# A change to a kernel

A Trainium2 kernel in raw Bass. Each change is traced through the code before it is run; then its result is given, and at the end why.

## The inputs

From the reference program:

~~~python
kernel_name = 'mk_seq_postln_d1_jaxref_r4_68da40'
~~~

The reference program's inputs, by name, type and shape:

~~~text
L0_attn_x: float32 [8, 2048, 256]
L0_attn_q_w: float32 [256, 256]
L0_attn_q_b: float32 [256]
L0_attn_k_w: float32 [256, 256]
L0_attn_k_b: float32 [256]
L0_attn_v_w: float32 [256, 256]
L0_attn_v_b: float32 [256]
L0_attn_conv_w: float32 [256, 1, 3]
L0_attn_conv_b: float32 [256]
L0_attn_out_w: float32 [256, 256]
L0_attn_out_b: float32 [256]
L0_ffn_ln_gamma: float32 [256]
L0_ffn_ln_beta: float32 [256]
L0_ffn_fc1_q: int32 [256, 1024]
L0_ffn_fc1_scales: float32 [2, 1024]
L0_ffn_fc1_bias: float32 [1024]
L0_ffn_fc2_q: int32 [1024, 256]
L0_ffn_fc2_scales: float32 [8, 256]
L0_ffn_fc2_bias: float32 [256]
~~~

## The kernel

This version passes the check below. Parts that the changes do not touch are left out, as marked.

~~~python
from contextlib import ExitStack
import concourse.bass as bass
from concourse import mybir
F32 = mybir.dt.float32
F32R = mybir.dt.float32r
I32 = mybir.dt.int32
ALU = mybir.AluOpType
ACT = mybir.ActivationFunctionType
AX = mybir.AxisListType
P = 128
B, N, C = 8, 2048, 256
H, D = 16, 16
NK = N // 2
F = 1024
QB = 512
NB = B * N // QB
BPB = N // QB
CC = C // P
FC = F // P
TT = QB // P
KB = QB // 2
KT = NK // P
G = 4
HG = H // G
KMAX = 3 * D
VC = 2 * D
# ... lines 27 to 30 left out
NCOLS = B1_C + FC
OB_R, B2_R, S1_R, S2_R = 0, C, 2 * C, 2 * C + CC * F
NROWS = S2_R + FC * C
def build_layer(nc, x, wq_t, wk_t, wv_t, wo_t, w1_q, w2_q, cols, rows, out):
    x_blk = x.rearrange("(n t p) c -> n p t c", t=TT, p=P)
    out_blk = out.rearrange("(n t p) c -> n p t c", t=TT, p=P)
    scratch = lambda name, shape: nc.dram_tensor(name, shape, F32, kind="Internal").ap()
    q_hi_d, q_lo_d = scratch("q_hi_d", [NB, C, QB]), scratch("q_lo_d", [NB, C, QB])
    k_hi_d, k_lo_d = scratch("k_hi_d", [B, C, NK]), scratch("k_lo_d", [B, C, NK])
    v_d = scratch("v_d", [B, NK, H * VC])
    o_d = scratch("o_d", [NB, H, VC, QB])
    rden_d = scratch("rden_d", [NB, H, QB])
    with ExitStack() as whole:
        keep = lambda name, shape, dt=F32: whole.enter_context(nc.sbuf_tensor(name, shape, dt))
        col = keep("col", [P, NCOLS])
        ident = keep("ident", [P, P])
        wo = keep("wo", [P, CC, C])
        w1_hi, w1_lo = keep("w1_hi", [P, CC, F], F32R), keep("w1_lo", [P, CC, F], F32R)
        w2_hi, w2_lo = keep("w2_hi", [P, FC, C], F32R), keep("w2_lo", [P, FC, C], F32R)
        b1, b1_half = keep("b1", [P, FC]), keep("b1_half", [P, FC])
        ob = keep("ob", [P, TT, C])
        b2_half = keep("b2_half", [P, TT, C])
        qb_scaled = keep("qb_scaled", [P, CC])
        minus_half = keep("minus_half", [P, TT])
        wq, wk, wv = (keep(n, [P, CC, C]) for n in ("wq", "wk", "wv"))
# ... lines 56 to 59 left out
def stage(nc):
    ctx = ExitStack()
    sb = lambda name, shape, dt=F32: ctx.enter_context(nc.sbuf_tensor(name, shape, dt))
    ps = lambda name, shape: ctx.enter_context(nc.psum_tensor(name, shape, F32))
    sem = lambda name: ctx.enter_context(nc.semaphore(name))
    return ctx, sb, ps, sem
def setup(nc, e):
    col, ident, wo, b1, b1_half, ob, b2_half = (e[k] for k in ("col", "ident", "wo", "b1", "b1_half", "ob", "b2_half"))
    w1_hi, w1_lo, w2_hi, w2_lo, qb_scaled, minus_half = (
        e[k] for k in ("w1_hi", "w1_lo", "w2_hi", "w2_lo", "qb_scaled", "minus_half"))
    ctx, sb, ps, sem = stage(nc)
    with ctx:
        row = sb("row", [1, NROWS])
        w1_int, w2_int = sb("w1_int", [P, CC, F], I32), sb("w2_int", [P, FC, C], I32)
        w1_f, w2_f = sb("w1_f", [P, CC, F]), sb("w2_f", [P, FC, C])
        w1_g = sb("w1_g", [P, CC, F])
        ones, half, quarter = sb("ones", [P, P]), sb("half", [1, P]), sb("quarter", [1, P])
        vb_wide = sb("vb_wide", [P, CC, P])
        scale_ps = [ps(f"scale_ps{i}", [P, 512]) for i in range(2)]
        ob_ps, b2_ps, b1_ps = ps("ob_ps", [P, C]), ps("b2_ps", [P, C]), ps("b1_ps", [P, FC])
        loaded, consts, masked = sem("loaded"), sem("consts"), sem("masked")
        scale_up, scale_used, dve_step = sem("scale_up"), sem("scale_used"), sem("dve_step")
        vb_up, w1_up, bias_up = sem("vb_up"), sem("w1_up"), sem("bias_up")
        loads = [(col[:, :], e["cols"]), (row[:, :], e["rows"]), (wo[:, :, :], e["wo_t"]),
# ... lines 84 to 86 left out
        NS = (CC * F + FC * C) // 512
# ... lines 88 to 99 left out
        def _(pool):
            pool.memset(ident[:, :], 0.0).then_inc(masked, 1)
            pool.memset(ones[:, :], 1.0).then_inc(consts, 1)
            pool.memset(half[:, :], 0.5).then_inc(consts, 1)
# ... lines 104 to 109 left out
        def _(pe):
# ... lines 111 to 119 left out
            for c in range(CC):
                pe.matmul(ob_ps[:, :], vb_wide[:, c, :], wo[:, c, :], start=c == 0, stop=False)
            pe.matmul(ob_ps[:, :], ones[0:1, :], row[:, OB_R:OB_R + C], start=False, stop=True).then_inc(bias_up, 1)
            pe.matmul(b2_ps[:, :], half[:, :], row[:, B2_R:B2_R + C], start=True, stop=True).then_inc(bias_up, 1)
            pe.wait_ge(w1_up, W1S)
            for f in range(FC):
                for c in range(CC):
                    last = pe.matmul(b1_ps[:, f:f + 1], w1_f[:, c, f * P:(f + 1) * P], col[:, BE_C + c:BE_C + c + 1],
                                     start=c == 0, stop=c == CC - 1)
            last.then_inc(bias_up, 1)
        @block.vector
        def _(dve):
            dve.wait_ge(consts, 4)
            dve.wait_ge(loaded, all_loaded)
            for c in range(CC):
                dve.tensor_scalar(vb_wide[:, c, :], ones[:, :], col[:, VB_C + c:VB_C + c + 1], None,
                                  ALU.mult).then_inc(vb_up, 1)
            dve.tensor_scalar(qb_scaled[:, :], col[:, QB_C:QB_C + CC], float(D) ** -0.5, None, ALU.mult)
            steps = 0
            for i in range(NS):
                dve.wait_ge(scale_up, i + 1)
                if i < W1S:
                    c, at = divmod(512 * i, F)
                    cut = (slice(None), c, slice(at, at + 512))
                    ints, full, hi, lo = w1_int[cut], w1_f[cut], w1_hi[cut], w1_lo[cut]
                    scales = scale_ps[i % 2][:, :]
                else:
                    k = 2 * (i - W1S)
                    cut = (slice(None), slice(k, k + 2), slice(None))
                    ints, full, hi, lo = w2_int[cut], w2_f[cut], w2_hi[cut], w2_lo[cut]
                    scales = scale_ps[i % 2][:, :].rearrange("p (a n) -> p a n", a=2)
                deq = dve.scalar_tensor_tensor(out=full, in0=ints, scalar=-128.0, in1=scales, op0=ALU.add, op1=ALU.mult)
                deq.then_inc(scale_used, 1)
                dve.wait_ge(scale_used, i + 1)
                if i < W1S:
                    dve.sem_inc(w1_up, 1)
                    g = w1_g[cut]
                    dve.tensor_scalar(g, full, col[:, GA_C + c:GA_C + c + 1], None, ALU.mult).then_inc(dve_step, 1)
# ... lines 158 to 163 left out
                dve.tensor_tensor(lo, full, hi.bitcast(F32), ALU.subtract)
            dve.wait_ge(bias_up, 3)
            for t in range(TT):
                dve.tensor_copy(ob[:, t, :], ob_ps[:, :])
                dve.tensor_copy(b2_half[:, t, :], b2_ps[:, :])
            dve.tensor_tensor(b1[:, :], b1_ps[:, :], col[:, B1_C:B1_C + FC], ALU.add).then_inc(dve_step, 1)
            dve.wait_ge(dve_step, steps + 1)
            dve.tensor_scalar(b1_half[:, :], b1[:, :], 0.5, None, ALU.mult)
def project(nc, e):
    x_blk, col, ident, wq, wk, wv, qb_scaled = (e[k] for k in ("x_blk", "col", "ident", "wq", "wk", "wv", "qb_scaled"))
    q_hi_d, q_lo_d, k_hi_d, k_lo_d, v_d = (e[k] for k in ("q_hi_d", "q_lo_d", "k_hi_d", "k_lo_d", "v_d"))
    ctx, sb, ps, sem = stage(nc)
    with ctx:
        two = range(2)
        x_in = [sb(f"x_in{i}", [P, TT, C]) for i in two]
        x_t = [sb(f"x_t{i}", [P, CC, QB + 1]) for i in two]
        conv = [sb(f"conv{i}", [P, CC, KB]) for i in two]
        acc = [sb(f"acc{i}", [P, CC, KB]) for i in two]
        q_f = [sb(f"q_f{i}", [P, CC, QB]) for i in two]
        q_hi = [sb(f"q_hi{i}", [P, CC, QB], F32R) for i in two]
        q_lo = [sb(f"q_lo{i}", [P, CC, QB], F32R) for i in two]
# ... lines 185 to 187 left out
        v_f = [sb(f"v_f{i}", [P, KB // P, H, VC]) for i in two]
        xt_ps = [ps(f"xt_ps{c}", [P, QB]) for c in range(CC)]
        q_ps = [ps(f"q_ps{c}", [P, QB]) for c in range(CC)]
        k_ps, v_ps = ps("k_ps", [P, CC, KB]), ps("v_ps", [P, KB // P, C])
        x_loaded = [sem(f"x_loaded{i}") for i in two]
        stored = [sem(f"stored{i}") for i in two]
        turned, xt_up, edge_up, acc_up, conv_up = (sem(n) for n in ("turned", "xt_up", "edge_up", "acc_up", "conv_up"))
        q_mm, k_mm, v_mm = sem("q_mm"), sem("k_mm"), sem("v_mm")
        q_up, k_up, v_up = sem("q_up"), sem("k_up"), sem("v_up")
        hi_up, lo_up, ones_up = sem("hi_up"), sem("lo_up"), sem("ones_up")
        begun = sem("sp_begun1")
# ... lines 199 to 201 left out
        def _(sp):
            def load(m, j):
                sp.wait_ge(turned, CC * (m + 1))
                sp.wait_ge(begun, 1)
                sp.dma_start(x_in[j % 2][:, :, :], x_blk[m]).then_inc(x_loaded[j % 2], 16)
            def store(b, j):
                m, i = BPB * b + j, j % 2
                sp.wait_ge(lo_up, 2 * m + 3)
                sp.wait_ge(begun, 1)
                sp.wait_ge(v_up, m + 2)
                sp.wait_ge(begun, 1)
                by_row = lambda a: a.rearrange("(c p) n -> p c n", p=P)
                sp.dma_start(by_row(q_hi_d[m]), q_hi[i][:, :, :].bitcast(F32)).then_inc(stored[i], 16)
                sp.dma_start(by_row(q_lo_d[m]), q_lo[i][:, :, :].bitcast(F32)).then_inc(stored[i], 16)
                keys = slice(j * KB, (j + 1) * KB)
                sp.dma_start(by_row(k_hi_d[b])[:, :, keys], k_hi[i][:, :, :].bitcast(F32)).then_inc(stored[i], 16)
                sp.dma_start(by_row(k_lo_d[b])[:, :, keys], k_lo[i][:, :, :].bitcast(F32)).then_inc(stored[i], 16)
                sp.dma_start(by_row(v_d[b][keys, :]), v_f[i][:, :, :, :].rearrange("p t h c -> p t (h c)"))\
                    .then_inc(stored[i], 16)
            sp.sem_inc(begun, 1)
            for given in (edge_up, q_mm, lo_up, conv_up, v_mm, k_up, v_up, *stored):
                sp.sem_inc(given, 1)
            sp.sem_inc(turned, CC * 2)
            load(0, 0)
            with sp.Fori(0, B - 1) as b:
                for j in range(BPB):
                    load(BPB * b + j + 1, j + 1)
                    store(b, j)
            for j in range(BPB):
                if j + 1 < BPB:
                    load(BPB * (B - 1) + j + 1, j + 1)
                store(B - 1, j)
            for i in two:
                sp.wait_ge(stored[i], 1 + ST * NB // 2)
        @block.tensor
        def _(pe):
            with pe.Fori(0, B) as b:
                for j in range(BPB):
                    m, i = BPB * b + j, j % 2
                    pe.wait_ge(x_loaded[i], 16 * (BPB // 2) * b + 16 * (j // 2 + 1))
                    for c in range(CC):
                        pe.wait_ge(xt_up, CC * m + c - CC + 1 + CC)
                        for t in range(TT):
                            last = pe.transpose(xt_ps[c][:, t * P:(t + 1) * P], x_in[i][:, t, c * P:(c + 1) * P],
                                                ident[:, :])
                        last.then_inc(turned, 1)
                    pe.wait_ge(xt_up, CC * m + 2 * CC)
                    for h in range(CC):
                        pe.wait_ge(q_up, CC * m + h + 1)
                        for c in range(CC):
                            last = pe.matmul(q_ps[h][:, :], wq[:, c, h * P:(h + 1) * P], x_t[i][:, c, 1:QB + 1],
                                             start=c == 0, stop=c == CC - 1)
                        last.then_inc(q_mm, 1)
                    pe.wait_ge(conv_up, 1 + CC * m + CC)
                    pe.wait_ge(k_up, 1 + CC * m)
                    for h in range(CC):
                        for c in range(CC):
                            last = pe.matmul(k_ps[:, h, :], wk[:, c, h * P:(h + 1) * P], conv[i][:, c, :],
                                             start=c == 0, stop=c == CC - 1)
                    last.then_inc(k_mm, 1)
                    pe.wait_ge(v_up, 1 + m)
                    for t in range(KB // P):
                        for c in range(CC):
                            last = pe.matmul(v_ps[:, t, :], conv[i][:, c, t * P:(t + 1) * P], wv[:, c, :],
                                             start=c == 0, stop=c == CC - 1)
                    last.then_inc(v_mm, 1)
        @block.scalar
        def _(act):
            act.sem_inc(xt_up, CC)
            act.sem_inc(q_up, CC)
            act.wait_ge(ones_up, 2)
            with act.Fori(0, B) as b:
                for j in range(BPB):
# ... lines 275 to 278 left out
                    for c in range(CC):
                        act.wait_ge(turned, CC * m + c + 1 + 2 * CC)
                        nc.scalar.activation(x_t[i][:, c, 1:QB + 1], xt_ps[c][:, :], ACT.Copy).then_inc(xt_up, 1)
                    act.wait_ge(lo_up, 1 + 2 * m)
                    for h in range(CC):
                        act.wait_ge(q_mm, 1 + CC * m + h + 1)
                        nc.scalar.activation(q_f[i][:, h, :], q_ps[h][:, :], ACT.Identity,
                                             bias=qb_scaled[:, h:h + 1], scale=float(D) ** -0.5).then_inc(q_up, 1)
                    act.wait_ge(k_mm, m + 1)
                    for h in range(CC):
                        nc.scalar.activation(k_f[i][:, h, :], k_ps[:, h, :], ACT.Identity,
                                             bias=col[:, KB_C + h:KB_C + h + 1]).then_inc(k_up, 1)
                    act.wait_ge(stored[i], 1 + before)
                    act.wait_ge(v_mm, 1 + m + 1)
                    nc.scalar.activation(v_f[i][:, :, :, 0:D], v_ps[:, :, :].rearrange("p t (h d) -> p t h d", h=H),
                                         ACT.Copy).then_inc(v_up, 1)
        @block.vector
        def _(dve):
            with dve.Fori(0, B) as b:
                for j in range(BPB):
# ... lines 299 to 303 left out
                    else:
                        dve.tensor_copy(x_t[i][:, :, 0:1], x_t[1 - i][:, :, QB:QB + 1]).then_inc(edge_up, 1)
# ... lines 306 to 309 left out
                    for c in range(CC):
                        dve.tensor_scalar(acc[0][:, c, :], x_t[i][:, c, 0:QB:2], w(c, 0), col[:, CB_C + c:CB_C + c + 1],
                                          ALU.mult, ALU.add).then_inc(acc_up, 1)
                    for c in range(CC):
                        dve.wait_ge(acc_up, 2 * CC * m + c + 1)
                        dve.scalar_tensor_tensor(out=acc[1][:, c, :], in0=x_t[i][:, c, 1:QB:2], scalar=w(c, 1),
                                                 in1=acc[0][:, c, :], op0=ALU.mult, op1=ALU.add).then_inc(acc_up, 1)
                    for c in range(CC):
                        dve.wait_ge(acc_up, 2 * CC * m + CC + c + 1)
                        dve.scalar_tensor_tensor(out=conv[i][:, c, :], in0=x_t[i][:, c, 2:QB + 1:2], scalar=w(c, 2),
                                                 in1=acc[1][:, c, :], op0=ALU.mult, op1=ALU.add).then_inc(conv_up, 1)
# ... lines 321 to 326 left out
        def _(pool):
            for i in two:
                pool.memset(v_f[i][:, :, :, :], 1.0).then_inc(ones_up, 1)
            with pool.Fori(0, B) as b:
                for j in range(BPB):
# ... lines 332 to 334 left out
                    pool.tensor_tensor(q_lo[i][:, :, :], q_f[i][:, :, :], q_hi[i][:, :, :].bitcast(F32),
                                       ALU.subtract).then_inc(lo_up, 1)
                    pool.wait_ge(hi_up, 2 * m + 2)
                    pool.tensor_tensor(k_lo[i][:, :, :], k_f[i][:, :, :], k_hi[i][:, :, :].bitcast(F32),
                                       ALU.subtract).then_inc(lo_up, 1)
def attention(nc, e):
    q_hi_d, q_lo_d, k_hi_d, k_lo_d, v_d, o_d, ident = (
        e[k] for k in ("q_hi_d", "q_lo_d", "k_hi_d", "k_lo_d", "v_d", "o_d", "ident"))
    ctx, sb, ps, sem = stage(nc)
    with ctx:
        two, groups = range(2), range(G)
        RING = 3
        q_s = [sb(f"q_s{g}", [P, HG, QB], F32R) for g in groups]
        k_s = [sb(f"k_s{g}", [P, 2, NK], F32R) for g in groups]
        v_s = [sb(f"v_s{g}", [P, KT, HG, VC]) for g in groups]
        probs = [sb(f"probs{i}", [P, HG, QB]) for i in two]
        half_max = [sb(f"half_max{i}", [P, TT * HG, 2]) for i in two]
        neg_max = [sb(f"neg_max{i}", [P, TT * HG]) for i in two]
        max_row = [sb(f"max_row{i}", [HG, QB], F32R) for i in two]
        o_sb = [sb(f"o_sb{i}", [P, QB]) for i in two]
        score_ps = [ps(f"score_ps{i}", [P, 2, QB]) for i in two]
        spare_ps = [ps(f"spare_ps{i}", [P, QB]) for i in range(RING)]
        pv_ps = ps("pv_ps", [P, QB])
        q_loaded = [sem(f"q_loaded{g}") for g in groups]
        kv_loaded = [sem(f"kv_loaded{g}") for g in groups]
        m_loaded = [sem(f"m_loaded{g}") for g in groups]
        o_stored = [sem(f"o_stored{i}") for i in two]
        first_mm, first_used, maxed, turned, row_up = (
            sem(n) for n in ("first_mm", "first_used", "maxed", "max_turned", "row_up"))
        scored, exped, pv_done, o_up, ones_up = (sem(n) for n in ("scored", "exped", "pv_done", "o_up", "k_ones_up"))
        begun = sem("sp_begun2")
# ... lines 366 to 368 left out
        def bank(s, u):
            return spare_ps[(4 * s + u + (s - TURN - 1 + KT) // KT) % RING]
        assert (4 * STEPS + G) % RING == 0
        block = ctx.enter_context(nc.Block())
        @block.sync
        def _(sp):
            def load_q(n, g):
                for h in half_rows:
                    for r, src in enumerate((q_hi_d, q_hi_d, q_lo_d)):
# ... lines 378 to 380 left out
            def load_kv(b, g):
                for h in half_rows:
                    for r, src in enumerate((k_hi_d, k_lo_d, k_hi_d)):
# ... lines 384 to 413 left out
            sp.sem_inc(begun, 1)
            for given in (*o_stored, *m_loaded, o_up, row_up):
                sp.sem_inc(given, 1)
# ... lines 417 to 423 left out
            with sp.Fori(0, B - 1) as b:
# ... lines 425 to 428 left out
            for i in two:
                sp.wait_ge(o_stored[i], 1 + OS * NB * G // 2)
# ... lines 431 to 435 left out
        def _(pe):
            def first(n, part, u):
                g, r = part // KT % G, part % KT
                n1 = n + part // STEPS
# ... lines 440 to 442 left out
                s = part - LEAD
                if s % KT == TURN + 1 and u == RING - 1 and s > TURN - KT:
                    pe.wait_ge(row_up, 1 + G * n + (s - TURN - 1 + KT) // KT + 1)
                else:
                    near = s % KT == TURN + 1 and u < RING - 1
                    pe.wait_ge(first_used, 4 * (STEPS * n + part) + u + 1 + near)
# ... lines 449 to 451 left out
            def turn_max(n, s, more):
                g = (s - TURN) // KT + 1
                pe.wait_ge(maxed, G * n + g + 1)
                pe.wait_ge(first_used, 4 * STEPS * n + (4 * (s + LEAD) + 2 if more else 4 * STEPS) + RING)
                for t in range(TT):
                    last = pe.transpose(bank(s, 4)[0:HG, t * P:(t + 1) * P], neg_max[g % 2][:, t * HG:(t + 1) * HG],
                                        ident[:, :])
                last.then_inc(turned, 1)
            def scores(n, s, a):
# ... lines 461 to 465 left out
                for h in half_rows:
                    last = pe.matmul(score_ps[a][:, h, :], k_s[g][:, a, t * P:(t + 1) * P],
                                     q_s[g][:, 2 * a + h, :], start=True, stop=True)
                last.then_inc(scored, 1)
            def weigh(n, s):
# ... lines 471 to 474 left out
                for h in range(HG):
                    last = pe.matmul(pv_ps[h * VC:(h + 1) * VC, :], v_s[g][:, t, h, :], probs[s % 2][:, h, :],
                                     start=t == 0, stop=t == KT - 1)
                last.then_inc(pv_done, 1)
            def one_block(n, more):
                for s in range(STEPS):
                    ahead = more or s + LEAD < STEPS
                    follow = more or s + 1 < STEPS
# ... lines 483 to 495 left out
                    if s % KT == TURN and (more or s + KT < STEPS):
                        turn_max(n, s, more or s + LEAD < STEPS)
            pe.sem_inc(first_used, RING)
            pe.sem_inc(exped, 2)
            for part in range(LEAD):
                for u in range(4):
                    first(0, part, u)
                if part - LEAD == TURN - KT:
                    turn_max(0, part - LEAD, True)
            scores(0, 0, 0)
            scores(0, 0, 1)
            with pe.Fori(0, NB - 1) as n:
                one_block(n, True)
            one_block(NB - 1, False)
        @block.scalar
        def _(act):
            def exps(n, s):
                n, s = (n + 1, 0) if s == STEPS else (n, s)
                k = STEPS * n + s
                for a in range(2):
                    if a == 0:
                        act.wait_ge(pv_done, k + 1)
                    act.wait_ge(scored, 2 * k + a + 1)
                    nc.scalar.activation(probs[s % 2][:, 2 * a:2 * a + 2, :], score_ps[a][:, :, :], ACT.Exp)\
                        .then_inc(exped, 1)
            def one_block(n, more):
                for s in range(STEPS):
                    if more or s + 1 < STEPS:
                        exps(n, s + 1)
                    if s % KT == KT - 1:
                        g = s // KT
                        act.wait_ge(o_stored[g % 2], 1 + OS * 2 * n + OS * (g // 2))
                        act.wait_ge(pv_done, STEPS * n + s + 1 + 2)
                        nc.scalar.activation(o_sb[g % 2][:, :], pv_ps[:, :], ACT.Copy).then_inc(o_up, 1)
            act.sem_inc(pv_done, 2)
            exps(0, 0)
            with act.Fori(0, NB - 1) as n:
                one_block(n, True)
            one_block(NB - 1, False)
        @block.vector
        def _(dve):
            def maxima(n, part):
                g, r = part // KT % G, part % KT
                t, a = r // 2, r % 2
                for u in range(4):
                    h, keys = u % 2, u // 2
                    i = 4 * (STEPS * n + part) + u
                    dve.wait_ge(first_mm, i + 1)
                    c = t * HG + 2 * a + h
                    dve.reduce_max(half_max[g % 2][:, c, keys:keys + 1], bank(part - LEAD, u)[:, :], AX.X)\
                        .then_inc(first_used, 1)
                if r == KT - 1:
                    dve.wait_ge(first_used, 4 * (STEPS * n + part + 1) + RING)
                    dve.tensor_reduce(neg_max[g % 2][:, :], half_max[g % 2][:, :, :], AX.X, ALU.max, negate=True)\
                        .then_inc(maxed, 1)
            def rows(n, s):
                g = (s - TURN) // KT + 1
                n, g = (n + 1, 0) if g == G else (n, g)
                slot, full = (g - 2, n + 1) if g >= 2 else (g + 2, n)
                dve.wait_ge(m_loaded[slot], 1 + ML * full)
                dve.wait_ge(turned, G * n + g + 1)
                dve.tensor_copy(max_row[g % 2][:, :], bank(s, 4)[0:HG, :]).then_inc(row_up, 1)
            def one_block(n, more):
                for s in range(STEPS):
                    if more or s + LEAD < STEPS:
                        maxima(n, s + LEAD)
                    if s % KT == TURN and (more or s + KT < STEPS):
                        rows(n, s)
            for g in groups:
                dve.memset(k_s[g][2 * KMAX:P, :, :].bitcast(F32), 1.0).then_inc(ones_up, 1)
            for part in range(LEAD):
                maxima(0, part)
                if part - LEAD == TURN - KT:
                    rows(0, part - LEAD)
            with dve.Fori(0, NB - 1) as n:
                one_block(n, True)
            one_block(NB - 1, False)
def finish(nc, e):
    x_blk, out_blk, o_d, rden_d, ident, wo = (e[k] for k in ("x_blk", "out_blk", "o_d", "rden_d", "ident", "wo"))
    w1_hi, w1_lo, w2_hi, w2_lo, b1, b1_half, ob, b2_half, minus_half = (
        e[k] for k in ("w1_hi", "w1_lo", "w2_hi", "w2_lo", "b1", "b1_half", "ob", "b2_half", "minus_half"))
    ctx, sb, ps, sem = stage(nc)
# ... lines 578 to 600 stand in the diff
        rstd = [sb(f"rstd{i}", [P, TT]) for i in range(3)]
        proj_ps = [ps(f"proj_ps{i}", [P, 2, C]) for i in two]
# ... lines 603 to 612 stand in the diff
        x1_up, x1b_up, hid_up, ht_mm, hhi_up, hlo_up = (
            sem(n) for n in ("x1_up", "x1b_up", "hid_up", "ht_mm", "hhi_up", "hlo_up"))
        fc1_mm, pre_up, act_up, ahi_up, alo_up, fc2_mm, r3_up, y_up = (
            sem(n) for n in ("fc1_mm", "pre_up", "act_up", "ahi_up", "alo_up", "fc2_mm", "r3_up", "y_up"))
# ... lines 617 to 631 stand in the diff
                sp.dma_start(x_in[j][:, :, :], x_blk[n]).then_inc(in_loaded[j], 16)
                for c in range(CC):
                    heads = slice(c * P // D, (c + 1) * P // D)
# ... lines 635 to 679 stand in the diff
            def turn_hidden(n):
                pe.wait_ge(hid_up, TT * n + TT)
                pe.wait_ge(hlo_up, 1 + CC * n)
                for c in range(CC):
# ... lines 684 to 724 stand in the diff
                act.wait_ge(fc1_mm, 1 + FC * n)
# ... lines 726 to 745 stand in the diff
                for t in range(TT):
                    dve.bn_stats(stats[k][:, t, :], src[:, t, :]).then_inc(st[k], 1)
                dve.drain()
                for t in range(TT):
                    dve.bn_aggr(mv[k][:, t, :], stats[k][:, t, :]).then_inc(st[k], 1)
                dve.wait_ge(st[k], SN * n + 2 * TT)
                dve.tensor_scalar(var_e[k][:, :], mv[k][:, :, 1], EPS, None, ALU.add).then_inc(st[k], 1)
            def normalise(n, k, src, dst, up):
                dve.wait_ge(pw[k], n + 1)
# ... lines 755 to 839 stand in the diff
    import numpy as np
    import concourse.bacc as bacc
    from concourse.bass_utils import run_bass_kernel_spmd
    def by_channel(v):
        return np.asarray(v).reshape(-1, P).T
    conv_w = np.asarray(L0_attn_conv_w).reshape(CC, P, 3).transpose(1, 0, 2).reshape(P, 3 * CC)
    cols = np.concatenate([by_channel(v) for v in (L0_attn_q_b, L0_attn_k_b, L0_attn_v_b, L0_attn_conv_b,
                                                   L0_ffn_ln_gamma, L0_ffn_ln_beta)]
                          + [conv_w, by_channel(L0_ffn_fc1_bias)], axis=1)
    rows = np.concatenate([np.asarray(v).reshape(1, -1) for v in (L0_attn_out_b, L0_ffn_fc2_bias, L0_ffn_fc1_scales,
                                                                  L0_ffn_fc2_scales)], axis=1)
    arrays = {
        "x": np.asarray(L0_attn_x).reshape(B * N, C),
        "wq_t": np.asarray(L0_attn_q_w).T, "wk_t": np.asarray(L0_attn_k_w).T,
        "wv_t": np.asarray(L0_attn_v_w).T, "wo_t": np.asarray(L0_attn_out_w).T,
        "w1_q": np.asarray(L0_ffn_fc1_q), "w2_q": np.asarray(L0_ffn_fc2_q),
        "cols": cols, "rows": rows,
    }
    arrays = {k: np.ascontiguousarray(v) for k, v in arrays.items()}
    nc = bacc.Bacc("TRN2", target_bir_lowering=False, num_devices=1)
    args = {k: nc.dram_tensor(k + "_in", v.shape, mybir.dt.from_np(v.dtype), kind="ExternalInput").ap()
            for k, v in arrays.items()}
    out = nc.dram_tensor("y_out_d", (B * N, C), F32, kind="ExternalOutput").ap()
    build_layer(nc, out=out, **args)
    r = run_bass_kernel_spmd(nc, [{k + "_in": v for k, v in arrays.items()}], core_ids=[0])
    return r.results[0]["y_out_d"].reshape(B, N, C)
~~~

## The check

Each version is built for the chip and then run in the instruction-level simulator with its race detector on. The run must end, and the outputs must be finite and agree with the reference within bounds. A version can fail by a data race, a semaphore race, a deadlock, NaN or inf, wrong values, a read of memory that it has not written, or a refusal by the build. The simulator fills memory that was never written with NaN and refuses most reads of bytes that still belong to an earlier tile. The race detector takes semaphore waits and drains, with what follows from them, as order. Queue order serves between TensorE's matmuls and transposes, except in the row-tile case below; on another engine it does not order a compute instruction's write after an earlier compute instruction's read, whatever the distance. It also counts as data races, when nothing orders them, two engines on one PSUM bank and 32-partition quadrant, reads included; two matmuls from different row tiles of one tiling mode into one bank and quadrant; and two Pool instructions in which different Q7 cores both read or both write the same 16 partitions, the cores being counted from each operand's start partition. A wait on an engine's compute instruction covers its earlier compute instructions. Most reads of SBUF or PSUM bytes last written under another tensor's name are refused, padding included.

## Change 1, to the kernel above

~~~diff
--- before.py
+++ after.py
@@ -578,23 +578,21 @@
     with ctx:
         two = range(2)
         RING = 4
+        UNROLL = 4
         x_in = [sb(f"x_res{i}", [P, TT, C]) for i in two]
         num = [sb(f"num{i}", [P, CC, QB]) for i in two]
         rden = [sb(f"rden{i}", [P, CC, QB]) for i in two]
-        DEN = NB * H // P
-        dens, rdens = sb("dens", [P, DEN, QB]), sb("rdens", [P, DEN, QB])
-        attn = [sb(f"attn{i}", [P, CC, QB]) for i in two]
-        x_ob = sb("x_ob", [P, TT, C])
-        r1 = sb("r1", [P, TT, C])
-        x1 = [sb(f"x1_{i}", [P, TT, C]) for i in two]
-        x1_b2 = [sb(f"x1_b2_{i}", [P, TT, C]) for i in two]
-        hid = sb("hid", [P, TT, C])
+        r1, x1, hid, r3 = (sb(name, [P, TT, C]) for name in ("r1", "x1", "hid", "r3"))
+        x1_b2 = [sb(f"x1_b2_{i}", [P, TT, C]) for i in range(UNROLL)]
         h_hi, h_lo = sb("h_hi", [P, CC, QB], F32R), sb("h_lo", [P, CC, QB], F32R)
         tanh, y = [sb(f"tanh{i}", [P, QB]) for i in two], [sb(f"y{i}", [P, QB]) for i in two]
         act_f = [sb(f"act_f{i}", [P, QB]) for i in range(RING)]
-        a_hi, a_lo = sb("a_hi", [P, FC, QB], F32R), sb("a_lo", [P, FC, QB], F32R)
-        r3 = sb("r3", [P, TT, C])
+        a_hi = [sb(f"a_hi{i}", [P, FC, QB], F32R) for i in two]
+        a_lo = [sb(f"a_lo{i}", [P, FC, QB], F32R) for i in two]
         y_out = [sb(f"y_out{i}", [P, TT, C]) for i in two]
+        DEN = NB * H // P
+        half_of = lambda tiles, k: tiles[k // 2][:, (k % 2) * TT // 2:(k % 2 + 1) * TT // 2, :].rearrange("p t c -> p (t c)")
+        dens, rdens = [half_of(x1_b2[2:4], k) for k in range(DEN)], [half_of(y_out, k) for k in range(DEN)]
         stats = [sb(f"stats{i}", [P, TT, 6]) for i in range(3)]
         mv = [sb(f"mv{i}", [P, TT, 2]) for i in range(3)]
         var_e = [sb(f"var_e{i}", [P, TT]) for i in range(3)]
@@ -603,10 +601,10 @@
         ht_ps = [ps(f"ht_ps{c}", [P, QB]) for c in range(CC)]
         fc1_ps = [ps(f"fc1_ps{i}", [P, QB]) for i in two]
         fc2_ps = [ps(f"fc2_ps{i}", [P, 2, C]) for i in two]
+        den_loaded = [sem(f"den_loaded{k}") for k in range(DEN)]
+        rden_stored = [sem(f"rden_stored{k}") for k in range(DEN)]
         in_loaded = [sem(f"in_loaded{i}") for i in two]
         out_stored = [sem(f"out_stored{i}") for i in two]
-        den_loaded = [sem(f"den_loaded{k}") for k in range(DEN)]
-        rden_stored = [sem(f"rden_stored{k}") for k in range(DEN)]
         rden_up, attn_up, xob_up, proj_mm, r1_up = (sem(n) for n in ("rden_up", "attn_up", "xob_up", "proj_mm", "r1_up"))
         st = [sem(f"st{i}") for i in range(3)]
         pw = [sem(f"pw{i}") for i in range(3)]
@@ -617,15 +615,26 @@
         sp_begun = sem("sp_begun3")
         LD = (1 + 2 * CC) * 16
         SN = 2 * TT + 1
+        FIRST, LAST = -2, NB + 1
+        TURNS = (NB - 4) // UNROLL
         block = ctx.enter_context(nc.Block())
-        def loop(eng, body):
-            with eng.Fori(0, NB // 2 - 1) as i:
-                for j in two:
-                    body(2 * i + j, i, j, True)
-            body(NB - 2, NB // 2 - 1, 0, True)
-            body(NB - 1, NB // 2 - 1, 1, False)
-        def after(i, j):
-            return (i, 1) if j == 0 else (i + 1, 0)
+        class Round:
+            def __init__(self, i, k):
+                self.i, self.k, self.n = i, k, UNROLL * i + 2 + k
+            def has(self, d):
+                return not isinstance(self.i, int) or 0 <= self.n + d < NB
+            def buf(self, d, count=2):
+                return (2 + self.k + d) % count
+            def pair(self, d):
+                return 2 * self.i + (2 + self.k + d) // 2
+        def rounds(eng, body):
+            for n in range(FIRST, 2):
+                body(Round(0, n - 2))
+            with eng.Fori(0, TURNS) as i:
+                for k in range(UNROLL):
+                    body(Round(i, k))
+            for n in range(2 + UNROLL * TURNS, LAST + 1):
+                body(Round(TURNS, n - 2 - UNROLL * TURNS))
         @block.sync
         def _(sp):
             def load(n, j):
@@ -635,45 +644,44 @@
                     sp.dma_start(num[j][:, c, :], o_d[n][heads, 0:D, :]).then_inc(in_loaded[j], 16)
                     each_row = rden_d[n][heads, :].unsqueeze(1).to_broadcast([P // D, D, QB])
                     sp.dma_start(rden[j][:, c, :], each_row).then_inc(in_loaded[j], 16)
-            def store(n, j):
-                sp.wait_ge(y_up, TT * n + TT)
-                sp.wait_ge(sp_begun, 1)
-                sp.dma_start(out_blk[n], y_out[j][:, :, :]).then_inc(out_stored[j], 16)
+            def body(r):
+                n = r.n
+                if r.has(0) and r.has(2):
+                    sp.wait_ge(r1_up, 2 * n + 3)
+                    sp.wait_ge(sp_begun, 1)
+                    load(n + 2, r.buf(2))
+                if r.has(-2):
+                    sp.wait_ge(y_up, 1 + TT * n - TT)
+                    sp.wait_ge(sp_begun, 1)
+                    sp.dma_start(out_blk[n - 2], y_out[r.buf(-2)][:, :, :]).then_inc(out_stored[r.buf(-2)], 16)
             sp.sem_inc(sp_begun, 1)
-            for given in (fc1_mm, attn_up, ht_mm, *out_stored, hlo_up, r1_up, r3_up, proj_mm):
+            for given in (fc1_mm, ht_mm, *out_stored, hlo_up, r1_up, r3_up, x1b_up, y_up):
                 sp.sem_inc(given, 1)
+            sp.sem_inc(fc2_mm, 3)
             all_dens = o_d.rearrange("n h c t -> (n h) c t")[:, D, :]
             all_rdens = rden_d.rearrange("n h t -> (n h) t")
             for k in range(DEN):
-                sp.dma_start(dens[:, k, :], all_dens[k * P:(k + 1) * P, :]).then_inc(den_loaded[k], 16)
+                sp.dma_start(dens[k], all_dens[k * P:(k + 1) * P, :]).then_inc(den_loaded[k], 16)
             for k in range(DEN):
                 sp.wait_ge(rden_up, k + 1)
-                sp.dma_start(all_rdens[k * P:(k + 1) * P, :], rdens[:, k, :]).then_inc(rden_stored[k], 16)
+                sp.dma_start(all_rdens[k * P:(k + 1) * P, :], rdens[k]).then_inc(rden_stored[k], 16)
                 if k == 0:
                     sp.wait_ge(rden_stored[0], 16)
                     for j in two:
                         load(j, j)
             for k in range(1, DEN):
                 sp.wait_ge(rden_stored[k], 16)
-            with sp.Fori(0, NB // 2 - 1) as i:
-                for j in two:
-                    n = 2 * i + j
-                    sp.wait_ge(xob_up, n + 1)
-                    sp.wait_ge(sp_begun, 1)
-                    load(n + 2, j)
-                    store(n, j)
-            for j in two:
-                store(NB - 2 + j, j)
+            rounds(sp, body)
             for j in two:
                 sp.wait_ge(out_stored[j], 1 + 16 * NB // 2)
         @block.tensor
         def _(pe):
             def project_out(n, j):
-                pe.wait_ge(attn_up, 1 + n + 1)
+                pe.wait_ge(attn_up, n + 1)
                 pe.wait_ge(r1_up, 1 + 2 * n)
                 for t in range(TT):
                     for c in range(CC):
-                        last = pe.matmul(proj_ps[t // 2][:, t % 2, :], attn[j][:, c, t * P:(t + 1) * P], wo[:, c, :],
+                        last = pe.matmul(proj_ps[t // 2][:, t % 2, :], num[j][:, c, t * P:(t + 1) * P], wo[:, c, :],
                                          start=c == 0, stop=c == CC - 1)
                     if t % 2:
                         last.then_inc(proj_mm, 1)
@@ -684,41 +692,41 @@
                     for t in range(TT):
                         last = pe.transpose(ht_ps[c][:, t * P:(t + 1) * P], hid[:, t, c * P:(c + 1) * P], ident[:, :])
                     last.then_inc(ht_mm, 1)
-            def fc1(n, tiles):
-                if tiles[0] == 0:
+            def fc1(n, f):
+                if f == 0:
                     pe.wait_ge(hlo_up, 1 + CC * n + CC)
-                for f in tiles:
-                    pe.wait_ge(pre_up, FC * 2 * n + 2 * f + 2)
-                    cut = slice(f * P, (f + 1) * P)
-                    pairs = [(w, h, c) for c in range(CC) for w, h in ((w1_hi, h_hi), (w1_lo, h_hi), (w1_hi, h_lo))]
-                    for i, (w, h, c) in enumerate(pairs):
-                        last = pe.matmul(fc1_ps[f % 2][:, :], w[:, c, cut], h[:, c, :], start=i == 0,
-                                         stop=i == len(pairs) - 1)
-                    last.then_inc(fc1_mm, 1)
-            def fc2(n, tiles):
-                if tiles[0] == 0:
+                pe.wait_ge(pre_up, FC * 2 * n + 2 * f + 2)
+                cut = slice(f * P, (f + 1) * P)
+                pairs = [(w, h, c) for c in range(CC) for w, h in ((w1_hi, h_hi), (w1_lo, h_hi), (w1_hi, h_lo))]
+                for i, (w, h, c) in enumerate(pairs):
+                    last = pe.matmul(fc1_ps[f % 2][:, :], w[:, c, cut], h[:, c, :], start=i == 0,
+                                     stop=i == len(pairs) - 1)
+                last.then_inc(fc1_mm, 1)
+            def fc2(n, j, part):
+                if part == 0:
                     pe.wait_ge(alo_up, FC * n + FC + RING)
                     pe.wait_ge(r3_up, 1 + 2 * n)
-                for t in tiles:
-                    cut = slice(t * P, (t + 1) * P)
-                    for f in range(FC):
-                        for i, (a, w) in enumerate(((a_hi, w2_hi), (a_hi, w2_lo), (a_lo, w2_hi))):
-                            last = pe.matmul(fc2_ps[t // 2][:, t % 2, :], a[:, f, cut], w[:, f, :],
-                                             start=f == 0 and i == 0, stop=f == FC - 1 and i == 2)
-                    if t % 2:
-                        last.then_inc(fc2_mm, 1)
-            def body(n, i, j, more):
-                fc1(n, range(FC // 2))
-                if more:
-                    project_out(n + 1, 1 - j)
-                fc1(n, range(FC // 2, FC))
-                fc2(n, range(TT - 1))
-                if more:
-                    turn_hidden(n + 1)
-                fc2(n, range(TT - 1, TT))
-            project_out(0, 0)
-            turn_hidden(0)
-            loop(pe, body)
+                t, half = part // 2, part % 2
+                cut = slice(t * P, (t + 1) * P)
+                for f in range(half * FC // 2, (half + 1) * FC // 2):
+                    for i, (a, w) in enumerate(((a_hi, w2_hi), (a_hi, w2_lo), (a_lo, w2_hi))):
+                        last = pe.matmul(fc2_ps[t // 2][:, t % 2, :], a[j][:, f, cut], w[:, f, :],
+                                         start=f == 0 and i == 0, stop=f == FC - 1 and i == 2)
+                if part % 4 == 3:
+                    last.then_inc(fc2_mm, 1)
+            def body(r):
+                n = r.n
+                for f in range(FC):
+                    if r.has(0):
+                        fc1(n, f)
+                    if f == 0 and r.has(1):
+                        project_out(n + 1, r.buf(1))
+                    if f == FC - 1 and r.has(1):
+                        turn_hidden(n + 1)
+                    if r.has(-1):
+                        for part in {FC - 2: (), FC - 1: (FC - 2, FC - 1)}.get(f, (f,)):
+                            fc2(n - 1, r.buf(-1), part)
+            rounds(pe, body)
         @block.scalar
         def _(act):
             def hidden_hi(n):
@@ -726,20 +734,21 @@
                 for c in range(CC):
                     act.wait_ge(ht_mm, 1 + CC * n + c + 1)
                     nc.scalar.activation(h_hi[:, c, :], ht_ps[c][:, :], ACT.Copy).then_inc(hhi_up, 1)
-            def body(n, i, j, more):
-                for f in range(FC):
-                    act.wait_ge(act_up, FC * n + f + 1)
-                    act.wait_ge(fc1_mm, 1 + FC * n + f + 1)
-                    nc.scalar.activation(tanh[f % 2][:, :], fc1_ps[f % 2][:, :], ACT.Tanh,
-                                         bias=b1_half[:, f:f + 1], scale=0.5).then_inc(pre_up, 1)
-                    nc.scalar.activation(y[f % 2][:, :], fc1_ps[f % 2][:, :], ACT.Identity,
-                                         bias=b1[:, f:f + 1]).then_inc(pre_up, 1)
-                if more:
+            def body(r):
+                n = r.n
+                if r.has(0):
+                    for f in range(FC):
+                        act.wait_ge(act_up, FC * n + f + 1)
+                        act.wait_ge(fc1_mm, 1 + FC * n + f + 1)
+                        nc.scalar.activation(tanh[f % 2][:, :], fc1_ps[f % 2][:, :], ACT.Tanh,
+                                             bias=b1_half[:, f:f + 1], scale=0.5).then_inc(pre_up, 1)
+                        nc.scalar.activation(y[f % 2][:, :], fc1_ps[f % 2][:, :], ACT.Identity,
+                                             bias=b1[:, f:f + 1]).then_inc(pre_up, 1)
+                if r.has(1):
                     hidden_hi(n + 1)
             act.sem_inc(pre_up, 4)
             act.sem_inc(act_up, 2)
-            hidden_hi(0)
-            loop(act, body)
+            rounds(act, body)
         @block.vector
         def _(dve):
             def statistics(n, k, src):
@@ -755,85 +764,110 @@
                 for t in range(TT):
                     dve.tensor_scalar(dst[:, t, :], src[:, t, :], mv[k][:, t, 0:1], rstd[k][:, t:t + 1],
                                       ALU.subtract, ALU.mult).then_inc(up, 1)
-            def before_ffn(n, j):
+            def residual_1(n, j):
                 dve.wait_ge(xob_up, n + 1)
                 for a in two:
-                    dve.wait_ge(proj_mm, 1 + 2 * n + a + 1)
-                    dve.tensor_tensor(r1[:, 2 * a:2 * a + 2, :], proj_ps[a][:, :, :], x_ob[:, 2 * a:2 * a + 2, :],
+                    dve.wait_ge(proj_mm, 2 * n + a + 1)
+                    dve.tensor_tensor(r1[:, 2 * a:2 * a + 2, :], proj_ps[a][:, :, :], x_in[j][:, 2 * a:2 * a + 2, :],
                                       ALU.add).then_inc(r1_up, 1)
-                dve.wait_ge(r1_up, 1 + 2 * n + 2)
-                statistics(n, 0, r1)
-                normalise(n, 0, r1, x1[j], x1_up)
-                dve.wait_ge(x1_up, TT * n + TT)
-                statistics(n, 1, x1[j])
-                dve.wait_ge(ht_mm, 1 + CC * n)
-                normalise(n, 1, x1[j], hid, hid_up)
+            def residual_3(n, slot):
+                dve.wait_ge(x1b_up, 1 + n + 1)
+                dve.wait_ge(y_up, 1 + TT * n)
+                for a in two:
+                    dve.wait_ge(fc2_mm, 2 * n + a + 1 + 3)
+                    dve.tensor_tensor(r3[:, 2 * a:2 * a + 2, :], fc2_ps[a][:, :, :],
+                                      x1_b2[slot][:, 2 * a:2 * a + 2, :], ALU.add).then_inc(r3_up, 1)
+            def hidden_lo(n):
                 for c in range(CC):
                     dve.wait_ge(hhi_up, CC * n + c + 1)
                     dve.tensor_tensor(h_lo[:, c, :], ht_ps[c][:, :], h_hi[:, c, :].bitcast(F32), ALU.subtract)\
                         .then_inc(hlo_up, 1)
-            def last_norm(n, half, j):
-                dve.wait_ge(x1b_up, n + 1)
-                for a in two:
-                    dve.wait_ge(fc2_mm, 2 * n + a + 1)
-                    dve.tensor_tensor(r3[:, 2 * a:2 * a + 2, :], fc2_ps[a][:, :, :],
-                                      x1_b2[j][:, 2 * a:2 * a + 2, :], ALU.add).then_inc(r3_up, 1)
-                dve.wait_ge(r3_up, 1 + 2 * n + 2)
-                statistics(n, 2, r3)
-                dve.wait_ge(out_stored[j], 1 + 16 * half)
-                normalise(n, 2, r3, y_out[j], y_up)
-            def upper(n, f):
+            def activate(n, j, f):
+                dve.wait_ge(alo_up, FC * n + f + 1)
+                dve.wait_ge(pre_up, FC * 2 * n + 2 * f + 2 + 4)
+                dve.scalar_tensor_tensor(out=act_f[f % RING][:, :], in0=tanh[f % 2][:, :], scalar=1.0,
+                                         in1=y[f % 2][:, :], op0=ALU.add, op1=ALU.mult).then_inc(act_up, 1)
+                if f == 0:
+                    dve.wait_ge(fc2_mm, 2 * n + 1)
                 dve.wait_ge(act_up, FC * n + f + 3)
-                dve.tensor_copy(a_hi[:, f, :], act_f[f % RING][:, :]).then_inc(ahi_up, 1)
-            def body(n, i, j, more):
-                half, other = after(i, j)
-                for f in range(FC):
-                    dve.wait_ge(alo_up, FC * n + f + 1)
-                    dve.wait_ge(pre_up, FC * 2 * n + 2 * f + 2 + 4)
-                    dve.scalar_tensor_tensor(out=act_f[f % RING][:, :], in0=tanh[f % 2][:, :], scalar=1.0,
-                                             in1=y[f % 2][:, :], op0=ALU.add, op1=ALU.mult).then_inc(act_up, 1)
-                    if f:
-                        upper(n, f - 1)
-                upper(n, FC - 1)
-                if more:
-                    before_ffn(n + 1, other)
-                last_norm(n, i, j)
+                dve.tensor_copy(a_hi[j][:, f, :], act_f[f % RING][:, :]).then_inc(ahi_up, 1)
+            def body(r):
+                n = r.n
+                tile = (lambda f: activate(n, r.buf(0), f)) if r.has(0) else (lambda f: None)
+                if r.has(-2):
+                    residual_3(n - 2, r.buf(-2, UNROLL))
+                tile(0)
+                if r.has(-2):
+                    dve.wait_ge(r3_up, 2 * n - 1)
+                    statistics(n - 2, 2, r3)
+                tile(1)
+                if r.has(1):
+                    residual_1(n + 1, r.buf(1))
+                if r.has(-2):
+                    dve.wait_ge(out_stored[r.buf(-2)], 1 + 16 * r.pair(-2))
+                    normalise(n - 2, 2, r3, y_out[r.buf(-2)], y_up)
+                tile(2)
+                if r.has(1):
+                    dve.wait_ge(r1_up, 2 * n + 5)
+                    statistics(n + 1, 0, r1)
+                tile(3)
+                if r.has(1):
+                    dve.wait_ge(x1b_up, 1 + n + 1)
+                    normalise(n + 1, 0, r1, x1, x1_up)
+                tile(4)
+                if r.has(1):
+                    dve.wait_ge(x1_up, TT * n + 2 * TT)
+                    statistics(n + 1, 1, x1)
+                tile(5)
+                if r.has(1):
+                    dve.wait_ge(ht_mm, 1 + CC * n + CC)
+                    normalise(n + 1, 1, x1, hid, hid_up)
+                tile(6)
+                if r.has(1):
+                    hidden_lo(n + 1)
+                tile(7)
             dve.sem_inc(alo_up, RING)
             for k in range(DEN):
                 dve.wait_ge(den_loaded[k], 16)
-                dve.reciprocal(rdens[:, k, :], dens[:, k, :]).then_inc(rden_up, 1)
-            before_ffn(0, 0)
-            loop(dve, body)
+                dve.reciprocal(rdens[k], dens[k]).then_inc(rden_up, 1)
+            rounds(dve, body)
         @block.gpsimd
         def _(pool):
             def root(n, k):
                 pool.wait_ge(st[k], SN * (n + 1))
                 pool.tensor_tensor(rstd[k][:, :], var_e[k][:, :], minus_half[:, :], ALU.pow).then_inc(pw[k], 1)
-            def inputs(n, half, j):
-                pool.wait_ge(proj_mm, 1 + 2 * n)
-                pool.wait_ge(in_loaded[j], LD * (half + 1))
-                pool.tensor_tensor(attn[j][:, :, :], num[j][:, :, :], rden[j][:, :, :], ALU.mult).then_inc(attn_up, 1)
-                pool.wait_ge(r1_up, 1 + 2 * n)
-                pool.tensor_tensor(x_ob[:, :, :], x_in[j][:, :, :], ob[:, :, :], ALU.add).then_inc(xob_up, 1)
-            def norms(n, j):
-                root(n, 0)
-                root(n, 1)
-                pool.wait_ge(x1_up, TT * n + TT)
-                pool.tensor_tensor(x1_b2[j][:, :, :], x1[j][:, :, :], b2_half[:, :, :], ALU.add).then_inc(x1b_up, 1)
-            def body(n, i, j, more):
-                half, other = after(i, j)
-                if more:
-                    inputs(n + 1, half, other)
-                for f in range(FC):
-                    pool.wait_ge(ahi_up, FC * n + f + 1)
-                    pool.tensor_tensor(a_lo[:, f, :], act_f[f % RING][:, :], a_hi[:, f, :].bitcast(F32), ALU.subtract)\
-                        .then_inc(alo_up, 1)
-                if more:
-                    norms(n + 1, other)
-                root(n, 2)
-            inputs(0, 0, 0)
-            norms(0, 0)
-            loop(pool, body)
+            def lower(n, j, f):
+                pool.wait_ge(ahi_up, FC * n + f + 1)
+                pool.tensor_tensor(a_lo[j][:, f, :], act_f[f % RING][:, :], a_hi[j][:, f, :].bitcast(F32), ALU.subtract)\
+                    .then_inc(alo_up, 1)
+            def body(r):
+                n = r.n
+                tile = (lambda f: lower(n, r.buf(0), f)) if r.has(0) else (lambda f: None)
+                tile(0)
+                if r.has(-2):
+                    root(n - 2, 2)
+                tile(1)
+                if r.has(2):
+                    j = r.buf(2)
+                    pool.wait_ge(in_loaded[j], LD * (r.pair(2) + 1))
+                    pool.tensor_tensor(num[j][:, :, :], num[j][:, :, :], rden[j][:, :, :], ALU.mult).then_inc(attn_up, 1)
+                tile(2)
+                if r.has(1):
+                    root(n + 1, 0)
+                tile(3)
+                if r.has(2):
+                    pool.tensor_tensor(x_in[j][:, :, :], x_in[j][:, :, :], ob[:, :, :], ALU.add).then_inc(xob_up, 1)
+                tile(4)
+                if r.has(1):
+                    root(n + 1, 1)
+                tile(5)
+                if r.has(1):
+                    pool.wait_ge(x1_up, TT * n + 2 * TT)
+                    pool.tensor_tensor(x1_b2[r.buf(1, UNROLL)][:, :, :], x1[:, :, :], b2_half[:, :, :], ALU.add)\
+                        .then_inc(x1b_up, 1)
+                tile(6)
+                tile(7)
+            rounds(pool, body)
 def kernel(L0_attn_x, L0_attn_q_w, L0_attn_q_b, L0_attn_k_w, L0_attn_k_b, L0_attn_v_w, L0_attn_v_b, L0_attn_conv_w,
            L0_attn_conv_b, L0_attn_out_w, L0_attn_out_b, L0_ffn_ln_gamma, L0_ffn_ln_beta, L0_ffn_fc1_q,
            L0_ffn_fc1_scales, L0_ffn_fc1_bias, L0_ffn_fc2_q, L0_ffn_fc2_scales, L0_ffn_fc2_bias):
~~~

### Trace

1. Hunks in order.
   - Buffers: `attn`, `x_ob`, and the second `x1` go. `x1_b2` grows to four and `a_hi`/`a_lo` double. `dens` becomes views of `x1_b2[2:4]`, and `rdens` views of `y_out`.
   - Semaphore declarations are reordered.
   - `Round`/`rounds` replace `loop`/`after`.
   - SP: new `body`; the given list drops `attn_up` and `proj_mm`, gains `x1b_up`, `y_up` and `fc2_mm` by 3.
   - PE: reads `num`; `fc1` per tile; `fc2` in eight parts, one block behind.
   - ACT: `body(r)`.
   - DVE: pieces interleaved with eight tiles; last norm two blocks behind.
   - Pool: in-place `num` and `x_in`, interleaved.

2. Indices. NB = 32, TURNS = 7. The prologue gives n = -2..1 through `Round(0, n - 2)`, the loop n = 2..29, and the tail n = 30..33 through `Round(7, n - 30)`. Inside the loop `has` is always True; n-2 ≥ 0 and n+2 ≤ 31, so it is right. Since n = 4i+2+k, `buf(d)` is (n+d)%2 or %4 and `pair(d)` is (n+d)//2. At n = -1, k = -3, so buf(1) = 0 for block 0. Indices close.

3. Space.
   - Kept tensors: ident 512, wo 2048, w1 16384, w2 16384, ob and b2_half 8192, wq/wk/wv 6144, small ones about 200, so about 49.9 thousand bytes.
   - Finish: x_in, num and rden 24576; r1, x1, hid and r3 16384; x1_b2 16384; h 8192; tanh and y 8192; act_f 8192; a_hi and a_lo 65536; y_out 8192; small 480. Total 156128.
   - The sum is about 206000. The Trainium skill's SBUF page gives about 208 KiB usable, 212992 bytes. It fits, with nearly 7000 bytes free on the printed tensors. PSUM tensors are unchanged.

4. Aliases. DEN = 4; `(k % 2) * TT // 2` gives 0 or 2, so each view is [P,2,256] flattened to 512 columns, matching QB. DMA fills each dens view before `wait_ge(den_loaded[k], 16)`, under the same tensor name.
   - Can Pool overwrite x1_b2_2 before the reciprocal reads it? Pool writes it for block 2 after a wait on `x1_up`, which DVE raises after all reciprocals. Ordered.
   - Can DVE overwrite `y_out0` while a rdens store still reads it? `out_stored` >= 1 is met by the given increment, so it gives nothing. The write for block 0 is in round 2. In round 1, `residual_1(2)` waited `xob_up` >= 3, which needs load(2), issued by SP only after `wait_ge(rden_stored[k], 16)` for every k. Ordered.
   - Loads 0 and 1 need rden_d rows of k = 0 only, which cover blocks 0..7.

5. Input reuse. `load(n + 2)` waits `r1_up` >= 2n+3: one given and 2n+2 from blocks 0..n. DVE raised that after reading `x_in` and after `proj_mm` and `xob_up`, so PE's read of `num` and Pool's reads of `rden` are finished. `in_loaded` expects 80 per load and (n+2)//2+1 loads; for block 2 that is 160. `attn_up` has no given now, and PE waits n+1; `proj_mm` has none, and DVE waits 2n+a+1. Both match.

6. `fc2`. Parts 0..5 go with f = 0..5, none with f = 6, and 6 and 7 with f = 7. Each t is split f = 0..3 and 4..7; start occurs only at f = 0, i = 0. In a bank, t = 0 ends before t = 1 starts; interleaved `fc1` and projection use other banks, so the cleared has-written bits, which the Trainium skill's PSUM page ties to bank and quadrant, cannot harm an open sum. Increments at parts 3 and 7: two a block.
   - `residual_3(n)` waits 2n+a+4, which is 3 + 2n + a+1.
   - `a_hi[j]` for block n waits `fc2_mm` >= 2n+1: 3 + 2(n-1), so blocks up to n-2 are read. Values 1, 3, 5 for n = 0, 1, 2. Pool's `a_lo` write follows by `ahi_up`.
   - PE waits `r3_up` >= 1+2(n-1) in round n, which frees both fc2 banks from block n-2.

7. Single buffers on DVE, where queue order does not cover a write after a read.
   - `r1`: its readers finish before the `x1_up` wait ahead of the second statistics.
   - `r3`: `wait_ge(y_up, 1 + TT * n)` covers the prior normalise.
   - `x1`: Pool's read closes by `x1b_up` >= 1+m for block m. DVE's own read in the second normalise closes through hid_up, `ht_mm`, `hhi_up`, waited in `hidden_lo`.
   - `hid`: `ht_mm` >= 1+CC*m.
   - `act_f`: a write waits `alo_up` of f-4, and Pool there waited `ahi_up` from the copy.
   - `mv`, `stats`: later `act_up` waits cover earlier DVE work. `rstd` is rewritten only after the next statistics' `st`.

8. `x1_b2` slot: Pool in round n writes (n+1)%4; its last reader is `residual_3(n-3)` in DVE round n-1. Pool's wait `x1_up` >= 4n+8 comes from round n, after it. The residual reads slot (n-2)%4, correct.

9. Given increments as semaphore races. `x1b_up` >= 1 (block 0): Pool's first increment depends on `x1_up` after that wait, so only SP can meet it. `y_up` >= 1: DVE has raised none yet. `fc2_mm` >= 1 in block 0: PE's first fc2 needs block 0's `alo_up`. `r1_up` >= 1: DVE needs PE's projection first. `ht_mm`, `hlo_up`, `fc1_mm` and `r3_up` have the same shape. No ambiguity remains.

10. Is there a cycle in a middle round? DVE `hidden_lo(n + 1)` sits before tile 7, while ACT's `hidden_hi(n + 1)` follows all its tiles. ACT tile 7 waits `act_up` >= 8n+8, that is 2 given and tiles through 5; PE `fc1(n, 7)` waits `pre_up` 16n+16, that is ACT tiles through 5. Both proceed without DVE tile 7. `turn_hidden` follows fc1(7) and needs `hid_up`, raised before tile 6. PE's fc2(n-1) at f = 0 needs `residual_3(n-2)`, before DVE tile 0, fed by PE round n-1.

11. Pool's waits. `root(n-2,2)` needs statistics before DVE tile 1; `attn` for n+2 needs load(n+2), whose SP predecessor stores block n-3, raised in DVE round n-1. `root(n+1,0)` needs DVE after tile 2, when tile 2 asks only `alo_up` of the previous block. DVE tile 6 asks Pool tile 2, and tile 7 asks Pool tile 3; neither waits on a later DVE item. `root(n+1,1)` follows DVE tile 4. No cycle.

12. Ends. Round -2: Pool prepares block 0. Round -1: PE projects and turns block 0, ACT waits `fc1_mm` >= 1. Round 32: fc2(31) waits `r3_up` >= 63, given by residual 30 in that DVE round. Round 33: residual 31, root, and the store waiting `y_up` >= 129 = 1+128. Each `out_stored` ends at 1+256.

13. Remaining PSUM overlap: DVE reads `ht_ps[0]` while ACT reads `ht_ps[1]`, separate banks, and `hhi_up` orders ACT before DVE on each. ACT's `h_hi` rewrite waits all eight fc1 tiles of the block. In-place Pool operations use identical patterns from partition 0.

14. Nothing failed. The riskiest new access is the last norm writing `y_out0` over rdens bytes; the `rden_stored` waits before `rounds(sp, body)`, reaching DVE through load(2) and `xob_up`, close it. The forecast is a pass; residual risk lies in SBUF margin and omitted lines.

Verdict before the run: it passes the check (chance of passing: 87 in 100).

### Result

The version passed the check.

## Why change 1 passed

A near version failed with a data race:

~~~text
RaceCondition: Single-core race (core 0)
WRITE(r3) without proper synchronization with prior op READ(r3) which is DVE instruction #6623, but this WRITE is only synchronized with DVE instructions through #6622.
Prior Instruction I-8917 : DVE TensorScalarPtr wait:S[pw2]>=31 out=[dt.float32@y_out0_set:[[1024, 128], [1, 256]]] in=[dt.float32@r3_set:[[1024, 128], [1, 256]], dt.float32@mv2_set:[[8, 128], [1, 1]], dt.float32@rstd2_set:[[4, 128], [1, 1]]] op0=AluOpType.subtract reverse0=False op1=AluOpType.mult reverse1=False apply_transpose=False is_tensor_scalar_addr=False is_scalar_tensor_tensor=False is_tensor_tensor_scan=False negate_second_output=False  update:S[y_up]++1
[cut]
~~~

From that version to this one:

~~~diff
--- before.py
+++ after.py
@@ -652,9 +652,9 @@
                     load(n + 2, r.buf(2))
                 if r.has(-2):
-                    sp.wait_ge(y_up, TT * n - TT)
+                    sp.wait_ge(y_up, 1 + TT * n - TT)
                     sp.wait_ge(sp_begun, 1)
                     sp.dma_start(out_blk[n - 2], y_out[r.buf(-2)][:, :, :]).then_inc(out_stored[r.buf(-2)], 16)
             sp.sem_inc(sp_begun, 1)
-            for given in (fc1_mm, ht_mm, *out_stored, hlo_up, r1_up, r3_up, x1b_up):
+            for given in (fc1_mm, ht_mm, *out_stored, hlo_up, r1_up, r3_up, x1b_up, y_up):
                 sp.sem_inc(given, 1)
             sp.sem_inc(fc2_mm, 3)
@@ -773,4 +773,5 @@
             def residual_3(n, slot):
                 dve.wait_ge(x1b_up, 1 + n + 1)
+                dve.wait_ge(y_up, 1 + TT * n)
                 for a in two:
                     dve.wait_ge(fc2_mm, 2 * n + a + 1 + 3)
~~~

The place where it could most easily have broken is `r3`, a single buffer on DVE before and after the change, whose last norm now runs two blocks behind. `normalise(n - 2, 2, r3, ...)` reads it, and the next round's `residual_3` overwrites it on the same engine. The check's rule, stated with the check, decides: outside TensorE, queue order does not order a compute instruction's write after an earlier compute instruction's read.

The line that keeps it right is `dve.wait_ge(y_up, 1 + TT * n)`. Each normalise of `r3` raises `y_up` TT = 4 times, and SP gives one, so before block n is written the value must be 1 + 4n: every read of `r3` for blocks 0..n-1 has completed. For block 0 the given increment meets it, and no earlier normalise of `r3` exists.

The near version lacked that wait. Its message names the pair: a WRITE of `r3`, and the READ in I-8917, a subtract/mult with `update:S[y_up]++1`, DVE instruction #6623, while the write was synchronised only through #6622. Its wait `S[pw2]>=31` is the one that stands before the loop over `t` in `normalise` for block 30, so #6623 is the first of that block's four normalise reads, and none of the four was covered. Block 30 is normalised in round 32, where `has(0)` is false and no `activate` runs; in earlier rounds the `act_up` waits of the tiles after the normalise cover its reads. The other two edits, the given `y_up` and SP's `1 + TT * n - TT`, shift the count by one to match.

On a chip. No chip run of this version is shown, and a pass in the simulator leaves that open.

The trace in hindsight. The forecast was right. Step 7 decided it: it names `wait_ge(y_up, 1 + TT * n)` as covering the prior normalise's reads of `r3`, the very pair the near version's run reports.

One clause of step 7 is false at the end: it says that later `act_up` waits cover `mv`, but rounds 32 and 33 run no `activate`, so there are no such waits. For `mv[2]`, read by block 30's normalise and rewritten for block 31, the `y_up` wait in `residual_3` is a cover, and so is the `dve.drain()` in `statistics`, ahead of the `bn_aggr` that rewrites it.

Recounted: SP's final wait is 1 + 4*33 - 4 = 129 = 1 + 128; `residual_3` for block 31 asks `fc2_mm` 66 and 67, and 3 + 64 = 67 arrive; `out_stored` ends at 1 + 256.

The pass settles, for the simulator, step 9's given increments and step 3's space. Step 3 rests partly on left-out lines ("small ones about 200").

To carry over. When a change makes a DVE buffer single or moves its rewrite into a later round, find, for each rewrite, a semaphore wait or an explicit drain that covers the very last earlier read by the same engine, since the check does not let DVE queue order do it.
